# A change to a kernel

A Trainium2 kernel in raw Bass for eight cores. Each change is traced through the code before it is run; then its result is given, and at the end why.

## The inputs

From the reference program:

~~~python
kernel_name = 'mk_seq_postln_d1_jaxref_2048_4cf0e2'
def setup_inputs(seed: int = 0):
    np.random.seed(seed)
    _w = jnp.asarray
    def _L0_attn_setup():
        import jax, jax.numpy as jnp
        import numpy as np
        DIM = 2048
        H = 16
        KV = 4
        D = DIM // H
        G = H // KV
        ROPE_MAX = 2048
        def _rope_cache():
            inv_freq = 1.0 / 10000.0 ** (jnp.arange(0, D, 2, dtype=jnp.float32) / D)
            t = jnp.arange(ROPE_MAX, dtype=jnp.float32)
            freqs = jnp.einsum('i,j->ij', t, inv_freq)
            emb = jnp.concatenate([freqs, freqs], axis=-1)
            return (jnp.cos(emb)[None, None], jnp.sin(emb)[None, None])
        def _rotate_half(x):
            x1, x2 = jnp.split(x, 2, axis=-1)
            return jnp.concatenate([-x2, x1], axis=-1)
        key = jax.random.key(seed)
        ks = jax.random.split(key, 9)
        s = 0.02
        return {'x': jax.random.normal(ks[0], (2, 2048, DIM), dtype=jnp.float32), 'wq': jax.random.normal(ks[1], (DIM, DIM), dtype=jnp.float32) * s, 'bq': jax.random.normal(ks[2], (DIM,), dtype=jnp.float32) * s, 'wk': jax.random.normal(ks[3], (D * KV, DIM), dtype=jnp.float32) * s, 'bk': jax.random.normal(ks[4], (D * KV,), dtype=jnp.float32) * s, 'wv': jax.random.normal(ks[5], (D * KV, DIM), dtype=jnp.float32) * s, 'bv': jax.random.normal(ks[6], (D * KV,), dtype=jnp.float32) * s, 'wo': jax.random.normal(ks[7], (DIM, DIM), dtype=jnp.float32) * s, 'bo': jax.random.normal(ks[8], (DIM,), dtype=jnp.float32) * s}
    _L0_attn_in = _L0_attn_setup()
    def _L0_ffn_setup():
        import jax, jax.numpy as jnp
        import numpy as np
        QMAX = 127.0
        EPS = 1e-08
        def _quant_dequant(v, axis):
            scale = jnp.max(jnp.abs(v), axis=axis, keepdims=True) / QMAX
            scale = jnp.maximum(scale, EPS)
            q = jnp.clip(jnp.round(v / scale), -QMAX, QMAX)
            return q * scale
        def _ste(v, axis):
            return v + jax.lax.stop_gradient(_quant_dequant(v, axis) - v)
        key = jax.random.key(seed)
        k1, k2, k3 = jax.random.split(key, 3)
        H, I = (2048, 5632)
        x = jax.random.normal(k1, (4, 2048, H), dtype=jnp.float32)
        w_gate_up = jax.random.normal(k2, (2 * I, H), dtype=jnp.float32) * H ** (-0.5)
        w_down = jax.random.normal(k3, (H, I), dtype=jnp.float32) * I ** (-0.5)
        return {'x': x, 'w_gate_up': w_gate_up, 'w_down': w_down}
    _L0_ffn_in = _L0_ffn_setup()
    _d = {
        "L0_attn_x": _L0_attn_in["x"],
        "L0_attn_wq": _L0_attn_in["wq"],
        "L0_attn_bq": _L0_attn_in["bq"],
        "L0_attn_wk": _L0_attn_in["wk"],
        "L0_attn_bk": _L0_attn_in["bk"],
        "L0_attn_wv": _L0_attn_in["wv"],
        "L0_attn_bv": _L0_attn_in["bv"],
        "L0_attn_wo": _L0_attn_in["wo"],
        "L0_attn_bo": _L0_attn_in["bo"],
        "L0_ffn_w_gate_up": _L0_ffn_in["w_gate_up"],
        "L0_ffn_w_down": _L0_ffn_in["w_down"],
    }
    _x0 = _d["L0_attn_x"]
    _d["L0_attn_x"] = jax.random.normal(jax.random.fold_in(jax.random.key(seed), 1), (4, 4096, 2048), dtype=_x0.dtype)
    del _x0
    return _d
~~~

## The kernel

This version passes the check below. Parts that the changes do not touch are left out, as marked.

~~~python
import contextlib
import numpy as np
import ml_dtypes
import concourse.bass as bass
import concourse.mybir as mybir
from concourse.bass_utils import run_bass_kernel_spmd
F32 = mybir.dt.float32
BF16 = mybir.dt.bfloat16
F16 = mybir.dt.float16
I32 = mybir.dt.int32
AF = mybir.ActivationFunctionType
ALU = mybir.AluOpType
AX = mybir.AxisListType
# ... lines 14 to 16 left out
        self.S, self.C, self.I, self.H, self.KV, self.TG = (4096, 2048, 5632,
                                                            16, 4, 1024)
        self.T = self.S // 2
        self.D = 128
        self.NC = self.C // 128
# ... lines 22 to 24 left out
        self.NI = self.I // 128
        self.NT = self.T // 128
        self.G = self.H // self.KV
        self.NOB = self.C // 512
def host_consts(cfg):
    D, H, G, TG = cfg.D, cfg.H, cfg.G, cfg.TG
    half = D // 2
# ... lines 32 to 49 left out
def host_beta(cfg, core_half):
    NG, NS, T = cfg.NG, cfg.NS, cfg.T
# ... lines 52 to 70 left out
class Prog:
# ... lines 72 to 74 left out
    def op(self, eng, meth, *args, waits=(), inc=None, **kw):
# ... lines 76 to 78 left out
        self.ops[eng].append((meth, args, kw, tuple(waits), inc))
        return tot
    def wait(self, eng, sem, val):
        if val > 0:
            self.ops[eng].append(("__wait__", (sem, val), {}, (), None))
    def sem_inc(self, eng, sem, k=1):
        tot = sem.will(k)
        self.ops[eng].append(("__inc__", (sem, k), {}, (), None))
# ... lines 87 to 118 left out
def _build(cfg, collect=None, fix=None):
    nc = bass.Bass("TRN2", target_bir_lowering=False)
    S, T, C, I, H, KV, HD, TG = (cfg.S, cfg.T, cfg.C, cfg.I, cfg.H, cfg.KV,
                                cfg.D, cfg.TG)
    NC, NS, NG, NMIX, NI, NT, NOB, G4 = (cfg.NC, cfg.NS, cfg.NG, cfg.NMIX,
# ... lines 124 to 147 left out
    x2_d = dt("x2_d", [T, C], BF16, kind="Internal").ap()
    h_d = dt("h_d", [T // 512, 128, NI * 512], F32, kind="Internal").ap()
    w2T_d = dt("w2T_d", [NC, 128, I], BF16, kind="Internal").ap()
    P = Prog()
    es = contextlib.ExitStack()
    with es:
        _s = lambda nm: Sem(es, nc, nm)
        pe, ve, ac, gp, bar = (_s("pe"), _s("ve"), _s("ac"), _s("gp"),
                               _s("bar"))
        def V(meth, *a, w=(), **k):
            return (ve, P.op("vector", meth, *a, waits=w, inc=(ve, 1), **k))
        def A(out, in_, func, w=(), **k):
            k.setdefault("bias", 0.0)
            k.setdefault("scale", 1.0)
            return (ac, P.op("scalar", "activation", out, in_, func, waits=w,
                             inc=(ac, 1), **k))
        def M(meth, *a, w=(), last=False, **k):
            n = P.op("tensor", meth, *a, waits=w,
                     inc=(pe, 1) if last else None, **k)
            return (pe, n) if last else None
        def GO(meth, *a, w=(), **k):
            return (gp, P.op("gpsimd", meth, *a, waits=w, inc=(gp, 1), **k))
        def D(sem, out, in_, w=()):
            return (sem, P.op("sync", "dma_start", out=out, in_=in_, waits=w,
                              inc=(sem, 16)))
        def GD(sem, out, in_, w=()):
            return (sem, P.op("gpsimd", "dma_start", out=out, in_=in_,
                              waits=w, inc=(sem, 16)))
        def barrier():
            for eng in Prog.ENGS:
                P.sem_inc(eng, bar, 1)
            t = bar.n
            for eng in Prog.ENGS:
                P.wait(eng, bar, t)
        def bcast3(ap, n):
            return bass.AP(ap.tensor, ap.offset,
                           [[ap.ap[0][0], 128], [0, n], [1, ap.ap[-1][1]]])
        BASE = 16512
        R2 = 65536
        CO = 131072
        R3 = CO + 4960
        def at(name, off, cols, dtp):
            return nc.alloc_sbuf_tensor_at(name, [128, cols], dtp,
                                           offset=BASE + off)
        co = [CO]
        def const(name, cols, dtp, size):
            t = at(name, co[0], cols, dtp)
            co[0] += (cols * size + 31) // 32 * 32
            assert co[0] <= R3
            return t
        onesb = const("onesb", 128, BF16, 2)
        onesf32 = const("onesf32", 128, F32, 4)
        idf32 = const("idf32", 128, F32, 4)
        idf16 = const("idf16", 128, F16, 2)
        beta = const("beta_s", NG * NS, F32, 4)
        bqs = const("bqs", H, F32, 4)
        bk = const("bk_s", KV, F32, 4)
        kmx = const("kmx", KV * 8, F32, 4)
        k2m = const("k2m", KV, F32, 4)
        q2c = const("q2c", 4, F32, 4)
        betaM = [const(f"betaM{i}", NS, F32, 4) for i in range(2)]
        sx_all = const("sx_all", NT, F32, 4)
        s1a = const("s1a", 2 * NI, F32, 4)
        s2a = const("s2a", NC, F32, 4)
        sha = const("sha", NT, F32, 4)
        rra = const("rra", NT, F32, 4)
# ... lines 214 to 220 stand in the diff
              for i in range(2)]
        pV = nc.alloc_psum_tensor("pV", [128, 1024], F32)
        pM = nc.alloc_psum_tensor("pM", [128, 1024], F32)
        half = lambda t, i: t[:, i * 512:(i + 1) * 512]
        xo = at("xo", 0, 32768, BF16)
        k_fm = at("k_fm", R2, KV * S, BF16)
        v_tm = at("v_tm", R2 + 32768, NS * KVD, BF16)
        stg = [at(f"stg{i}", R3 + i * 8192, 2048, F32) for i in range(3)]
        wkb = at("wkb_s", R3 + 24576, 8192, BF16)
        wvb = at("wvb_s", R3 + 40960, 8192, BF16)
        bvb = at("bvb", R3 + 57344, KVD, F32)
        tree_s = [at(f"tree{i}", R3 + i * 4096, 2048, BF16) for i in range(4)]
        pvraw = at("pvraw", R3 + 16384, TG, F32)
        rcp = at("rcp", R3 + 20480, TG, F32)
        ato = [at(f"ato{i}", R3 + 24576 + i * 2048, TG, BF16)
               for i in range(2)]
        pring = at("pring", R3 + 28672, 12 * TG, BF16)
        wqb = [at("wq0", R3 + 59392, 2048, BF16),
               at("wq1", R3 + 53248, 2048, BF16)]
        qpre = at("qpre", R3 + 63488, TG, BF16)
        qh = [at("qh0", R3 + 65536, TG, BF16), at("qh1", R3 + 57344, TG, BF16)]
        sq = at("sq", R3 + 67584, TG, BF16)
        mask = at("mask_s", R3 + 69632, TG, BF16)
        rts = at("rts_s", R3 + 71680, H * HD, BF16)
        wo = at("wo_s", 0, NC * C, BF16)
        xqT = at("xqT", R2, NC * T, BF16)
        xt = [at(f"xt{i}", R3 + 28672 + i * 8192, C, F32) for i in range(2)]
        bob = at("bob", R3 + 45056, C, F32)
        ati = [at("ati0", R3 + 59392, 2048, BF16),
               at("ati1", R3 + 53248, 2048, BF16)]
        q16 = [at("q160", R3 + 63488, C, F16), at("q161", R3 + 67584, C, F16)]
        x2b = at("x2b", R3 + 71680, C, BF16)
        wraw = ([at("wraw0", R3, C, F32)] +
                [at(f"wraw{i}", (i - 1) * 8192, C, F32) for i in (1, 2, 3)])
        wq16 = [at("wqh0", R3 + 8192, C, F16), at("wqh1", R3 + 28672, C, F16)]
        wT = [[at("wT00", R3 + 12288, C, BF16), at("wT01", R3 + 16384, C, BF16)],
              [at("wT10", R3 + 32768, C, BF16), at("wT11", R3 + 36864, C, BF16)]]
        rowb = at("rowb", R3 + 20480, T, F32)
        hmax = at("hmax", R3 + 40960, T, F32)
        w2Ts = at("w2Ts", R3 + 49152, I, BF16)
        sg = [at(f"sgl{i}", R3 + 60416 + i * 2048, 512, F32) for i in range(2)]
        hab = [at(f"hab{i}", R3 + 64512 + i * 2048, 512, F32)
               for i in range(2)]
        hst = [at(f"hst{i}", R3 + 68608 + i * 2048, 512, F32)
               for i in range(4)]
        w2raw = at("w2raw", 24576, I, F32)
        w2q16 = at("w2q16", 47104, I, F16)
        gt = [at(f"gt{i}", 58368 + i * 2048, 512, F32) for i in range(2)]
        ldc = _s("ldc")
        t_ob = V("memset", onesb[:], 1.0)
        t_o = V("memset", onesf32[:], 1.0)
        t_c = V("memset", c1536[:], 1536.0)
        t_eps = V("memset", ceps[:], 1e-5)
        D(ldc, bk[:], bk_d)
        D(ldc, bqs[:], bq_d)
        D(ldc, beta[:], beta_d)
        n_c = D(ldc, bvb[:], bass.AP(bv_d.tensor, bv_d.offset,
                                     [[0, 128], [1, KVD]]))
        lst = [_s(f"lst{i}") for i in range(3)]
        lwq = [_s("lwq0"), _s("lwq1")]
        sc_n = 0
        st_free = {}
        def stage(src, cast_eng, dst, w=()):
            nonlocal sc_n
            i = sc_n % 3
            sc_n += 1
            ld = D(lst[i], stg[i][:], src,
# ... lines 288 to 313 left out
        n_id = D(ldr, idf16[:], idh_d)
# ... lines 315 to 323 left out
        banks = [half(pS[0], 0), half(pS[0], 1), half(pS[1], 0),
# ... lines 325 to 404 left out
        def q_pre(n):
            h = n % H
            qs[n] = A(qpre[:], pM[:], AF.Identity, bias=bqs[:, h:h + 1],
                      scale=128.0 ** -0.5, w=[q_mm[n], t_bq])
            m_free[0] = m_free[1] = [qs[n]]
        def q_rot(n):
            h = n % H
            tok = None
            for th in range(2):
                tok = M("matmul", half(pM, th), rts[:, h * 128:(h + 1) * 128],
                        qpre[:, th * 512:(th + 1) * 512], start=True,
                        stop=True, w=[qs[n], n_id] + m_free[th],
                        last=(th == 1))
# ... lines 418 to 445 left out
        for o in range(8):
# ... lines 447 to 452 left out
            if o == 0:
                bs = [(bn + i) % 6 for i in range(4)]
                tk = {}
# ... lines 456 to 496 left out
        t = V("tensor_reduce", k2m[:], kmx[:].rearrange("p (k o) -> p k o",
                                                        k=KV),
              axis=AX.X, op=ALU.max, w=[kmx_t])
# ... lines 500 to 514 left out
        def scores(k):
# ... lines 516 to 525 left out
            for th in range(2):
                s_tok[k] = M("matmul", half(pS[k % 2], th),
# ... lines 528 to 530 left out
                             last=(th == 1))
        def exps(k):
# ... lines 533 to 540 left out
            e_tok[k] = A(slot(k), pS[k % 2][:], AF.Exp,
                         bias=betaM[n % 2][:, kb:kb + 1], w=w)
# ... lines 543 to 632 left out
        def load_at(tt, w):
            g = tt // 8
            src = at_d[g].rearrange("h p t -> p h t")[
                :, :, (tt % 8) * 128:(tt % 8 + 1) * 128]
            at_ld[tt] = D(lat[tt % 2],
                          ati[tt % 2][:].rearrange("p (h t) -> p h t", t=128),
                          src, w=list(w) + [at_st[g * H + H - 2],
# ... lines 640 to 711 left out
        def transposes(srcs, first):
# ... lines 713 to 717 left out
            for j, s in enumerate(srcs):
                tok = M("transpose", ps[:, j * 128:(j + 1) * 128], s,
                        idf16[:], w=w if j == 0 else (),
                        last=(j == len(srcs) - 1))
            return b, ps, tok
        wld, quant_t, sc_t, rc_t = {}, {}, {}, {}
        wtr_t, wt_ev, mm_done = {}, {}, {}
# ... lines 725 to 748 left out
        def quant(r, w=()):
            if r >= 2 * NI:
                return
            b = qbuf(r)
            wl = list(w) + ([wtr_t[q_user[b]]] if b in q_user else [])
            quant_t[r] = A(wq16[b][:], wraw[rbuf(r)][:], AF.Identity,
                           bias=c1536[:], scale=qsc[:, 4 + r % 4:5 + r % 4],
                           w=[rc_t[r], t_c, wld[r]] + wl)
            q_user[b] = r
            if r >= 2:
                load_w(r + 4)
        def w_transposes(p, k, w=()):
            if not 0 <= p < NI:
                return
            r, hf = 2 * p + k // 2, k % 2
            b, ps, tok = transposes(
                [wq16[qbuf(r)][:, (hf * 8 + j) * 128:(hf * 8 + j + 1) * 128]
                 for j in range(8)], [quant_t[r], n_id])
            wtr_t[r] = tok
            t = V("tensor_scalar",
                  wT[p % 2][r % 2][:, hf * 1024:(hf + 1) * 1024], ps, 1536.0,
                  None, ALU.subtract,
                  w=[tok] + list(w) + ([mm_done[p - 2]] if p >= 2 else []))
            trb["ev"][b] = t
            wt_ev[p, k] = t
        xev = {}
        def x_transposes(tt):
            for hf in range(2):
                b, ps, tok = transposes(
                    [q16[tt % 2][:, (hf * 8 + j) * 128:(hf * 8 + j + 1) * 128]
                     for j in range(8)], [qx_t[tt], n_id])
                q16_rd[tt] = tok
                o = xqT[:, hf * 8 * T + tt * 128:]
                dst = bass.AP(o.tensor, o.offset,
                              [[o.ap[0][0], 128], [T, 8], [1, 128]])
                t = V("tensor_scalar", dst,
                      ps.rearrange("p (k c) -> p k c", k=8), 1536.0, None,
                      ALU.subtract, w=[tok])
                trb["ev"][b] = t
                xev[tt] = t
        def row_of(cols, dst, tmp, wcol, ps, wps):
            tr = None
            for j in range(4):
                t1 = V("tensor_scalar", tmp[:, j * 128:(j + 1) * 128],
                       onesf32[:], cols[j], None, ALU.mult,
                       w=[t_o] + (list(wcol) if j == 0 else []))
            for j in range(4):
                tr = M("transpose", ps[:, j * 128:(j + 1) * 128],
                       tmp[:, j * 128:(j + 1) * 128], idf32[:],
                       w=[t1, n_id] + list(wps) if j == 0 else (),
                       last=(j == 3))
            return tr, V("tensor_copy", dst, ps[:, 0:512], w=[tr])
        t_row, sx_t = {}, {}
        tr_prev = []
        def x_row(k, tmp, ps, w):
            nonlocal tr_prev
            tr, t_row[k] = row_of(
                [sx_all[:, k * 4 + j:k * 4 + j + 1] for j in range(4)],
                rowb[:, k * 512:(k + 1) * 512], tmp,
                [sx_t[k * 4 + 3]] + list(w) + tr_prev, ps,
                [pv_cp[NH - 1]] + tr_prev)
            tr_prev = [tr, t_row[k]]
        y_ev = {}
        rows_tmp = at("rows_tmp", R3 + 12288, 512, F32)
        load_xt(0)
        load_xt(1)
        for tt in range(NT):
            for ob in range(NOB):
                bank = banks[ob]
                tok = None
                w = [at_ld[tt], wo_ld]
                w += [y_ev[tt - 1, ob]] if tt else [e_tok[NK - 1],
                                                   e_tok[NK - 2]]
                for h in range(H):
                    tok = M("matmul", bank, ati[tt % 2][:, h * 128:(h + 1) * 128],
                            wo[:, h * C + ob * 512:h * C + (ob + 1) * 512],
                            start=(h == 0), stop=(h == H - 1),
                            w=w if h == 0 else (), last=(h == H - 1))
                y = xt[tt % 2]
                y_ev[tt, ob] = V("tensor_tensor",
                                 y[:, ob * 512:(ob + 1) * 512], bank,
                                 y[:, ob * 512:(ob + 1) * 512], ALU.add,
                                 w=[tok, xb_t[tt]])
                t = V("bn_stats", bst[:, ob * 6:(ob + 1) * 6],
                      y[:, ob * 512:(ob + 1) * 512], w=[y_ev[tt, ob]])
                if ob == 2:
                    if tt:
                        x_transposes(tt - 1)
                        if tt % 4 == 0:
                            x_row(tt // 4 - 1, rows_tmp, half(pV, 0),
                                  [norm_t[NH - 1]])
                    if tt == 14:
                        w_transposes(0, 0)
                        w_transposes(0, 1)
                    if tt == 15:
                        w_transposes(0, 2)
# ... lines 845 to 851 stand in the diff
            tn = V("tensor_scalar", y[:], y[:], lnst[:, 0:1], lnst[:, 3:4],
                   ALU.subtract, ALU.mult, w=[t])
            t = V("reduce_max", lnw[:, 0:1], y[:], axis=AX.X,
                  apply_absolute_value=True, w=[tn])
            sx_t[tt] = V("tensor_scalar", sx_all[:, tt:tt + 1], lnw[:, 0:1],
                         1.0 / 127.0, 1e-8, ALU.mult, ALU.max, w=[t])
            t = V("reciprocal", lnw[:, 1 + tt % 2:2 + tt % 2],
                  sx_all[:, tt:tt + 1],
                  w=[sx_t[tt]] + ([qx_t[tt - 2]] if tt >= 2 else []))
            qx_t[tt] = A(q16[tt % 2][:], y[:], AF.Identity, bias=c1536[:],
                         scale=lnw[:, 1 + tt % 2:2 + tt % 2],
                         w=[t, tn, t_c] +
                         ([q16_rd[tt - 2]] if tt >= 2 else []))
            x2c_t[tt] = A(x2b[:], y[:], AF.Identity,
                          w=[tn] + ([x2_st[tt - 1]] if tt else []))
            xt_free[tt] = [x2c_t[tt], qx_t[tt]]
            x2_st[tt] = D(sx2, x2_d[tt * 128:(tt + 1) * 128, :], x2b[:],
                          w=[x2c_t[tt]])
            if tt + 2 < NT:
                load_at(tt + 2, [wo_mm])
            load_xt(tt + 2)
            if tt == 0:
                sums(NH - 1)
                for part in range(4):
                    recip(NH - 1, part)
# ... lines 877 to 879 left out
            if tt == 13:
                absmax(0)
                quant(0)
                load_w(1)
            if tt == 14:
                absmax(1)
                quant(1)
        lw2 = _s("lw2")
        sp_w2 = _s("sp_w2")
        sp_h4 = [_s(f"sp_h{i}") for i in range(4)]
        w2ld, w2quant_t = {}, {}
        def load_w2(b):
            if b < NC:
                w2ld[b] = D(lw2, w2raw[:], w2_d[b * 128:(b + 1) * 128, :],
                            w=[w2quant_t[b - 1]] if b else [wo_mm])
# ... lines 895 to 899 left out
        xr = [xt_free[NT - 2][0], xt_free[NT - 1][0], x2_st[NT - 1]]
        t_hz = V("memset", hmax[:], 0.0, w=xr + [(gp, gp.n)])
        w2rc, w2tr, w2store = {}, {}, {}
        def w2_absmax(b, part):
            q = qsc[:, 8 + part:9 + part]
            HI = I // 2
            t = V("reduce_max", q, w2raw[:, part * HI:(part + 1) * HI],
                  axis=AX.X, apply_absolute_value=True, w=[w2ld[b]])
            if part:
                t = V("tensor_tensor", qsc[:, 10:11], qsc[:, 8:9],
                      qsc[:, 9:10], ALU.max, w=[t])
                t = V("tensor_scalar", s2a[:, b:b + 1], qsc[:, 10:11],
                      1.0 / 127.0, 1e-8, ALU.mult, ALU.max, w=[t])
                w2rc[b] = V("reciprocal", qsc[:, 11:12], s2a[:, b:b + 1],
                            w=[t] + ([w2quant_t[b - 1]] if b else []))
        def w2_quant(b):
            w2quant_t[b] = A(w2q16[:], w2raw[:], AF.Identity, bias=c1536[:],
                             scale=qsc[:, 11:12],
                             w=[w2rc[b], w2ld[b]] +
                             ([w2tr[b - 1]] if b else []))
            load_w2(b + 1)
        def w2_batch(b, j):
            n = min(8, NI - j * 8)
            bk, ps, tok = transposes(
                [w2q16[:, (j * 8 + i) * 128:(j * 8 + i + 1) * 128]
                 for i in range(n)], [w2quant_t[b]])
            w2tr[b] = tok
            w = [tok]
            if j == 0:
                w += [w2store[b - 1]] if b else [wo_mm, q16_rd[NT - 1]]
            t = V("tensor_scalar", w2Ts[:, j * 1024:j * 1024 + n * 128],
                  ps[:, 0:n * 128], 1536.0, None, ALU.subtract, w=w)
            trb["ev"][bk] = t
            if j == (NI - 1) // 8:
                w2store[b] = D(sp_w2, w2T_d[b], w2Ts[:], w=[t])
# ... lines 935 to 951 stand in the diff
                         ALU.mult,
                         w=[silu_t[s], sc_t[2 * p + 1]] +
                         ([hs_t[s - 4], hmo[s - 4]] if s >= 4 else
                          xr + tr_prev + [q16_rd[NT - 1]]))
            hs_t[s] = D(sp_h4[s % 4], h_d[k][:, p * 512:(p + 1) * 512],
                        hst[s % 4][:], w=[stt_t[s]])
            ab_t = A(hab[s % 2][:], hst[s % 4][:], AF.Abs,
                     w=[stt_t[s]] + ([hmo[s - 2]] if s >= 2 else []))
            hm_t[k] = V("tensor_tensor", hmax[:, k * 512:(k + 1) * 512],
# ... lines 961 to 968 stand in the diff
            elif s == 1:
                absmax(3)
                quant(3, xr)
            elif s == 2:
                w_transposes(1, 0, xr)
                w_transposes(1, 1)
                quant(4)
# ... lines 976 to 987 stand in the diff
                absmax(2 * (p + 2))
            if k == 3:
                absmax(2 * (p + 2) + 1)
            if s >= 1:
                finish_h(s - 1)
            wm = [wt_ev[p, 1], wt_ev[p, 3], t_row.get(k, t_hz)]
            if s >= 3:
                wm.append(stt_t[s - 3])
            else:
                wm += [y_ev[NT - 1, 3], t_row[2 if s == 0 else 3]]
            if p == 0:
                wm.append(xev[k * 4 + 3])
            tok = None
            for gu in range(2):
                for c in range(NC):
                    tok = M("matmul", pGU[s % 3][:, gu * 512:(gu + 1) * 512],
                            wT[p % 2][gu][:, c * 128:(c + 1) * 128],
                            xqT[:, c * T + k * 512:c * T + (k + 1) * 512],
                            start=(c == 0), stop=(c == NC - 1),
                            w=wm if gu == 0 and c == 0 else (),
                            last=(c == NC - 1))
            if k == 3:
                mm_done[p] = tok
            if s == 0:
                x_transposes(NT - 1)
                x_row(3, hst[0], half(pV, 0), xr + [q16_rd[NT - 1]])
            gt_t[s] = V("tensor_tensor", gt[s % 2][:], pGU[s % 3][:, 0:512],
                        rowb[:, k * 512:(k + 1) * 512], ALU.mult,
                        w=[tok] + ([silu_t[s - 2]] if s >= 2 else []))
            silu_t[s] = A(sg[s % 2][:], gt[s % 2][:], AF.Silu,
# ... lines 1018 to 1198 stand in the diff
            P.wait("sync", so_[i], so_[i].n)
        blk = es.enter_context(nc.Block())
        @blk.sync
        def _(e):
            P.replay("sync", e, nc, collect, fix)
        @blk.tensor
        def _(e):
            P.replay("tensor", e, nc, collect, fix)
        @blk.vector
        def _(e):
            P.replay("vector", e, nc, collect, fix)
        @blk.scalar
        def _(e):
            P.replay("scalar", e, nc, collect, fix)
        @blk.gpsimd
        def _(e):
            P.replay("gpsimd", e, nc, collect, fix)
    return nc
def build(cfg):
    m = {}
    _build(cfg, collect=m)
    return _build(cfg, fix=m)
def make_in_maps(cfg, x, wq, bq_, wk, bk_, wv, bv_, wo, bo_, w1, w2,
                 n_cores=8):
    consts = host_consts(cfg)
# ... lines 1224 to 1229 left out
    shared = dict(
        wqb=cc(f(wq).T.reshape(16, 128, cfg.H, cfg.D).transpose(2, 1, 0, 3)
# ... lines 1232 to 1234 left out
        bqT=cc(f(bq_).reshape(cfg.H, cfg.D).T),
        bkT=cc(f(bk_).reshape(cfg.KV, cfg.D).T),
# ... lines 1237 to 1239 left out
    for c in range(n_cores):
        b, hf = divmod(c, 2)
        r = hf * cfg.T
        xrot = np.roll(x[b], -r, axis=0)
        xb = xrot.reshape(8, 512, 4, 4, 128).transpose(0, 2, 4, 3, 1)
        in_maps.append(dict(shared, xb=cc(xb.reshape(8, 4, 128, 2048)),
                            x_own=cc(x[b, r:r + cfg.T]),
                            beta=host_beta(cfg, hf)))
    return in_maps
def kernel(L0_attn_x, L0_attn_wq, L0_attn_bq, L0_attn_wk, L0_attn_bk,
# ... lines 1250 to 1257 left out
    res = run_bass_kernel_spmd(nc, in_maps, core_ids=list(range(8)))
    B = x.shape[0]
    outs = np.empty((B, cfg.S, cfg.C), dtype=np.float32)
    for c in range(8):
        b, half = divmod(c, 2)
        outs[b, half * cfg.T:(half + 1) * cfg.T] = res.results[c]["out"]
    return outs
~~~

## The check

Each version is built for the chip and then run in the instruction-level simulator with its race detector on. The run must end, and the outputs must be finite and agree with the reference within bounds. A version can fail by a data race, a semaphore race, a deadlock, NaN or inf, wrong values, a read of memory that it has not written, or a refusal by the build. The simulator fills memory that was never written with NaN and refuses most reads of bytes that still belong to an earlier tile.

## Change 1, to the kernel above

~~~diff
--- before.py
+++ after.py
@@ -214,7 +214,7 @@
         qsc = const("qsc", 16, F32, 4)
         c1536 = const("c1536", 1, F32, 4)
         ceps = const("ceps", 1, F32, 4)
-        bst = const("bst", 24, F32, 4)
+        bst = const("bst", 96, F32, 4)
         lnst = const("lnst", 8, F32, 4)
         lnw = const("lnw", 8, F32, 4)
         pS = [nc.alloc_psum_tensor(f"pS{i}", [128, 1024], F32)
@@ -845,7 +845,8 @@
                         w_transposes(0, 3)
             wo_mm = tok
             t = V("bn_aggr", lnst[:, 0:2],
-                  bst[:].rearrange("p (a b) -> p a b", b=6), w=[t])
+                  bst[:, 0:24].rearrange("p (a b) -> p a b", b=6),
+                  w=[t])
             t = A(lnst[:, 2:3], lnst[:, 1:2], AF.Sqrt, bias=ceps[:],
                   w=[t, t_eps])
             t = V("reciprocal", lnst[:, 3:4], lnst[:, 2:3], w=[t])
@@ -935,17 +936,17 @@
         NST = 4 * NI
         w2plan = {}
         for b in range(NC):
-            s0 = (NST - 14) * b // NC
+            s0 = (NST - 24) * b // NC
             for i, f in enumerate(
                     [lambda b=b: w2_absmax(b, 0), lambda b=b: w2_absmax(b, 1),
                      lambda b=b: w2_quant(b)] +
                     [lambda b=b, j=j: w2_batch(b, j)
                      for j in range((NI + 7) // 8)]):
-                w2plan.setdefault(s0 + 4 + i, []).append(f)
+                w2plan.setdefault(s0 + 4 + i + (i > 2), []).append(f)
         silu_t, gt_t, stt_t, hm_t, hs_t, hmo = {}, {}, {}, {}, {}, {}
         pGU = [pS[0], pS[1], pV]
         def finish_h(s):
-            p, k = divmod(s, 4)
+            p, k = steps[s]
             stt_t[s] = V("scalar_tensor_tensor", hst[s % 4][:],
                          pGU[s % 3][:, 512:1024],
                          s1a[:, 2 * p + 1:2 * p + 2], sg[s % 2][:], ALU.mult,
@@ -961,8 +962,138 @@
                         hab[s % 2][:], hmax[:, k * 512:(k + 1) * 512],
                         ALU.max, w=[ab_t, hm_t.get(k, t_hz)])
             hmo[s] = hm_t[k]
+        HI2 = NI // 2
+        HW = HI2 * 128
+        MAGIC = 12582912.0
+        lsl = [_s(f"lsl{i}") for i in range(3)]
+        lhr = [_s("lhr0"), _s("lhr1")]
+        lx2 = [_s(f"lx2{i}") for i in range(6)]
+        so_ = [_s(f"so{i}") for i in range(4)]
+        slab = [at("slab0", 0, HI2 * 512, BF16),
+                at("slab1", R2, HI2 * 512, BF16),
+                at("slab2", R2 + 22528, HI2 * 512, BF16)]
+        hraw = [at("hraw0", 24576, HW, F32), at("hraw1", 35840, HW, F32)]
+        hq = [[at(f"hq{i}{j}", o, HW, BF16) for j, o in enumerate(oo)]
+              for i, oo in enumerate(((47104, R3), (52736, R3 + 5632),
+                                      (R3 + 49152, R3 + 28672),
+                                      (R3 + 54784, R3 + 34304),
+                                      (R2 + 45056, R2 + 50688)))]
+        x2c = [at(f"x2c{i}", 58368 + i * 1024, 512, BF16) for i in range(6)]
+        rtmp = at("rtmp", 22528, 512, F32)
+        yt = [at(f"yt{i}", o, C, F32)
+              for i, o in enumerate((R2 + 56320, R3 + 12288, R3 + 60416,
+                                     R3 + 40960))]
+        s2row = at("s2row", R3 + 68608, C, F32)
+        pY = banks
+        pX = [half(pM, 0), half(pM, 1)]
+        seq = [(tg, ob, hf) for tg in range(NT // 4) for ob in range(NOB)
+               for hf in range(2)]
+        sl_ld, sl_free = {}, {}
+        def load_slab(n, w=()):
+            if n >= len(seq):
+                return
+            _, ob, hf = seq[n]
+            w = list(w) + ([sl_free[n - 3]] if n >= 3 else [])
+            for b in range(4):
+                sl_ld[n] = D(lsl[n % 3],
+                             slab[n % 3][:, b * HW:(b + 1) * HW],
+                             w2T_d[ob * 4 + b][:, hf * HW:(hf + 1) * HW],
+                             w=w if b == 0 else ())
+        hseq = [(tg * 4 + j, hf) for tg in range(NT // 4) for hf in range(2)
+                for j in range(4)]
+        hr_ld, hr_free = {}, {}
+        def load_h(n, w=()):
+            if n >= 2 * NT:
+                return
+            tt, hf = hseq[n]
+            src = h_d[tt // 4].rearrange("p (i t) -> p i t", t=512)
+            hr_ld[n] = D(lhr[n % 2],
+                         hraw[n % 2][:].rearrange("p (i t) -> p i t", t=128),
+                         src[:, hf * HI2:(hf + 1) * HI2,
+                             (tt % 4) * 128:(tt % 4 + 1) * 128],
+                         w=list(w) + ([hr_free[n - 2]] if n >= 2 else []))
+        t_rr, t_sh = {}, {}
+        px_free = [[], []]
+        tmp_rd = []
+        def h_scale(g4):
+            px = pX[0]
+            tk = None
+            for j in range(4):
+                tt = g4 * 4 + j
+                tk = M("transpose", px[:, j * 128:(j + 1) * 128],
+                       hmax[:, tt * 128:(tt + 1) * 128], idf32[:],
+                       w=[hm_t[g4]] + px_free[0] if j == 0 else (),
+                       last=(j == 3))
+            c0, c1 = g4 * 4, g4 * 4 + 4
+            t = V("tensor_reduce", qsc[:, 0:4],
+                  px[:, 0:512].rearrange("p (k c) -> p k c", k=4), axis=AX.X,
+                  op=ALU.max, w=[tk] + [t_rr[g] for g in t_rr])
+            px_free[0] = [t]
+            t = V("tensor_tensor", qsc[:, 4:8], qsc[:, 0:4],
+                  sx_all[:, c0:c1], ALU.mult, w=[t])
+            t = V("tensor_scalar", sha[:, c0:c1], qsc[:, 4:8], 1.0 / 127.0,
+                  1e-8, ALU.mult, ALU.max, w=[t])
+            t = V("reciprocal", qsc[:, 8:12], sha[:, c0:c1], w=[t])
+            t_sh[g4] = V("tensor_tensor", rra[:, c0:c1], qsc[:, 8:12],
+                         sx_all[:, c0:c1], ALU.mult, w=[t])
+        def scale_row(cols, dst, w):
+            nonlocal tmp_rd
+            t1 = None
+            for j in range(4):
+                t1 = V("tensor_scalar", rtmp[:, j * 128:(j + 1) * 128],
+                       onesf32[:], cols[j], None, ALU.mult,
+                       w=[t_o] + list(w) + tmp_rd if j == 0 else ())
+            tr = None
+            for j in range(4):
+                tr = M("transpose", pX[1][:, j * 128:(j + 1) * 128],
+                       rtmp[:, j * 128:(j + 1) * 128], idf32[:],
+                       w=[t1, n_id] + px_free[1] if j == 0 else (),
+                       last=(j == 3))
+            tmp_rd = [tr]
+            t = V("tensor_copy", dst, pX[1], w=[tr])
+            px_free[1] = [t]
+            return t
+        def h_row(g4):
+            t_rr[g4] = scale_row(
+                [rra[:, g4 * 4 + j:g4 * 4 + j + 1] for j in range(4)],
+                rowb[:, g4 * 512:(g4 + 1) * 512], [t_sh[g4], quant_t[87]])
+        hq_t, hq_rd = {}, {}
+        def quant_h(n, w=()):
+            if n >= 2 * NT:
+                return
+            tt, hf = hseq[n]
+            hr = hraw[n % 2]
+            t = V("tensor_tensor",
+                  hr[:].rearrange("p (i t) -> p i t", t=128),
+                  hr[:].rearrange("p (i t) -> p i t", t=128),
+                  bcast3(rowb[:, tt * 128:(tt + 1) * 128], HI2),
+                  ALU.mult, w=[hr_ld[n], t_rr[tt // 4]])
+            hr_free[n] = V("tensor_scalar", hq[tt % 5][hf][:], hr[:], MAGIC,
+                           MAGIC, ALU.add, ALU.subtract,
+                           w=[t] + list(w) +
+                           ([hq_rd[tt - 5, hf]] if tt >= 5 else []))
+            hq_t[tt, hf] = hr_free[n]
+            load_h(n + 2)
+        def ffn2_early(e):
+            if e == 0:
+                load_slab(0, [quant_t[87], w2store[NC - 1]])
+            if e == 3:
+                w = [hs_t[s] for s in range(NST - 9, NST - 5)]
+                w += [hs_t[s] for s in range(NST - 13, NST - 9)]
+                load_h(0, w + [w2quant_t[NC - 1]])
+                load_h(1)
+                h_scale(0)
+            if e == 4:
+                h_row(0)
+            if e in (5, 6, 7):
+                quant_h(e - 5, [w2tr[NC - 1], w2store[NC - 1]])
+        steps = [divmod(i, 4) for i in range(NST)]
+        L = NI - 1
+        steps[-8:] = [(L - 1, 0), (L - 1, 1), (L, 0), (L, 1),
+                      (L - 1, 2), (L, 2), (L - 1, 3), (L, 3)]
         for s in range(NST):
-            p, k = divmod(s, 4)
+            p, k = steps[s]
+            e = s - (NST - 8)
             if s == 0:
                 absmax(2)
                 quant(2)
@@ -976,12 +1107,19 @@
             elif s == 3:
                 w_transposes(1, 2)
                 w_transposes(1, 3)
-            else:
+            elif e < 0:
                 if k == 2:
                     quant(2 * (p + 2))
                 if k == 0:
                     quant(2 * (p + 1) + 1)
                 w_transposes(p + 1, k)
+            elif e == 0:
+                quant(2 * L + 1)
+                w_transposes(L, 0)
+                w_transposes(L, 1)
+            elif e == 1:
+                w_transposes(L, 2)
+                w_transposes(L, 3)
             for f in w2plan.get(s, ()):
                 f()
             if k == 1:
@@ -1018,181 +1156,110 @@
                           scale=s1a[:, 2 * p:2 * p + 1],
                           w=[gt_t[s], sc_t[2 * p]] +
                           ([stt_t[s - 2]] if s >= 2 else []))
+            if e >= 0:
+                ffn2_early(e)
         finish_h(NST - 1)
-        for i in range(4):
-            P.wait("sync", sp_h4[i], sp_h4[i].n)
-        P.wait("sync", sp_w2, sp_w2.n)
-        P.wait("vector", ve, ve.n)
-        P.wait("scalar", ac, ac.n)
-        P.wait("tensor", pe, pe.n)
-        barrier()
-        HI2 = NI // 2
-        lsl = [_s(f"lsl{i}") for i in range(3)]
-        lhr = [_s("lhr0"), _s("lhr1")]
-        lx2 = [_s("lx20"), _s("lx21")]
-        so_ = [_s(f"so{i}") for i in range(4)]
-        slab = [at(f"slab{i}", i * 22528, HI2 * 512, BF16) for i in range(3)]
-        hq = [at(f"hq{i}", 67584 + i * 11264, I, BF16) for i in range(5)]
-        x2t_ = [at("x2s0", 123904, C, BF16), at("x2s1", R3 + 16384, C, BF16)]
-        yt = [at(f"yt{i}", R3 + o, C, F32)
-              for i, o in enumerate((0, 8192, 49152, 57344))]
-        hraw = [at("hraw0", R3 + 28672, I // 2, F32),
-                at("hraw1", R3 + 65536, I // 2, F32)]
-        pY = [half(pS[0], 0), half(pS[0], 1), half(pS[1], 0), half(pS[1], 1),
-              half(pV, 0), half(pV, 1)]
-        pX = [half(pM, 0), half(pM, 1)]
-        MAGIC = 12582912.0
-        seq = [(tg, ob, hf) for tg in range(NT // 4) for ob in range(NOB)
-               for hf in range(2)]
-        sl_ld, sl_free = {}, {}
-        def load_slab(n):
-            if n >= len(seq):
-                return
-            _, ob, hf = seq[n]
-            w = [sl_free[n - 3]] if n >= 3 else []
-            for b in range(4):
-                sl_ld[n] = D(lsl[n % 3],
-                             slab[n % 3][:, b * HI2 * 128:(b + 1) * HI2 * 128],
-                             w2T_d[ob * 4 + b][:, hf * HI2 * 128:
-                                               (hf + 1) * HI2 * 128],
-                             w=w if b == 0 else ())
-        hr_ld, hr_free = {}, {}
-        def load_h(n):
-            if n >= 2 * NT:
-                return
-            tt, hf = divmod(n, 2)
-            src = h_d[tt // 4].rearrange("p (i t) -> p i t", t=512)
-            hr_ld[n] = D(lhr[n % 2],
-                         hraw[n % 2][:].rearrange("p (i t) -> p i t", t=128),
-                         src[:, hf * HI2:(hf + 1) * HI2,
-                             (tt % 4) * 128:(tt % 4 + 1) * 128],
-                         w=[hr_free[n - 2]] if n >= 2 else ())
-        load_h(0)
-        load_h(1)
-        load_slab(0)
-        load_slab(1)
+        ffn1_mm = tok
+        h_all = [hs_t[s] for s in range(NST - 4, NST)]
+        load_slab(1, [ffn1_mm])
         load_slab(2)
-        t_rr = {}
-        tr_last = []
-        for g4 in range(NT // 4):
-            px = pX[0]
-            tk = None
-            for j in range(4):
-                tt = g4 * 4 + j
-                tk = M("transpose", px[:, j * 128:(j + 1) * 128],
-                       hmax[:, tt * 128:(tt + 1) * 128], idf32[:],
-                       w=([tr_last[1]] if tr_last else []) if j == 0 else (),
-                       last=(j == 3))
-            c0, c1 = g4 * 4, g4 * 4 + 4
-            t = V("tensor_reduce", qsc[:, 0:4],
-                  px[:, 0:512].rearrange("p (k c) -> p k c", k=4), axis=AX.X,
-                  op=ALU.max, w=[tk])
-            tl = t
-            t = V("tensor_tensor", qsc[:, 4:8], qsc[:, 0:4],
-                  sx_all[:, c0:c1], ALU.mult, w=[t])
-            t = V("tensor_scalar", sha[:, c0:c1], qsc[:, 4:8], 1.0 / 127.0,
-                  1e-8, ALU.mult, ALU.max, w=[t])
-            t = V("reciprocal", qsc[:, 8:12], sha[:, c0:c1], w=[t])
-            t = V("tensor_tensor", rra[:, c0:c1], qsc[:, 8:12],
-                  sx_all[:, c0:c1], ALU.mult, w=[t])
-            tr, t_rr[g4] = row_of(
-                [rra[:, c0 + j:c0 + j + 1] for j in range(4)],
-                rowb[:, g4 * 512:(g4 + 1) * 512], yt[0],
-                [t] + tr_last, pX[1], tr_last)
-            tr_last = [tr, tl, t_rr[g4]]
-        t_s2 = {}
-        for g4 in range(NOB):
-            tr, t_s2[g4] = row_of(
-                [s2a[:, g4 * 4 + j:g4 * 4 + j + 1] for j in range(4)],
-                hmax[:, g4 * 512:(g4 + 1) * 512], yt[0], tr_last,
-                pX[1], tr_last)
-            tr_last = [tr, t_s2[g4]]
-        hq_t = {}
-        hq_rd = {}
-        def quant_h(tt):
-            for hf in range(2):
-                n = 2 * tt + hf
-                hr = hraw[n % 2]
-                t = V("tensor_tensor",
-                      hr[:].rearrange("p (i t) -> p i t", t=128),
-                      hr[:].rearrange("p (i t) -> p i t", t=128),
-                      bcast3(rowb[:, tt * 128:(tt + 1) * 128], HI2),
-                      ALU.mult, w=[hr_ld[n], t_rr[tt // 4]])
-                hr_free[n] = V("tensor_scalar",
-                               hq[tt % 5][:, hf * HI2 * 128:
-                                          (hf + 1) * HI2 * 128], hr[:], MAGIC,
-                               MAGIC, ALU.add, ALU.subtract,
-                               w=[t] + ([hq_rd[tt - 5]] if tt >= 5 else []))
-                hq_t[tt] = hr_free[n]
-                load_h(n + 2)
+        quant_h(3)
+        quant_h(4, [wtr_t[86], quant_t[87]])
+        quant_h(5)
+        quant_h(6, [ffn1_mm])
+        quant_h(7)
+        xseq = [(tg * 4 + j, ob) for tg in range(NT // 4)
+                for ob in range(NOB) for j in range(4)]
         x2_ld, x2_free = {}, {}
-        def load_x2(tt):
-            if tt < NT:
-                x2_ld[tt] = D(lx2[tt % 2], x2t_[tt % 2][:],
-                              x2_d[tt * 128:(tt + 1) * 128, :],
-                              w=[x2_free[tt - 2]] if tt >= 2 else ())
-        load_x2(0)
-        load_x2(1)
-        for tt in range(5):
-            quant_h(tt)
-        ev_t, out_t, ev_n = {}, {}, 0
-        y_free = {}
-        def layer_norm(tt, w):
+        def load_x2(n):
+            if n < len(xseq):
+                tt, ob = xseq[n]
+                x2_ld[n] = D(lx2[n % 6], x2c[n % 6][:],
+                             x2_d[tt * 128:(tt + 1) * 128,
+                                  ob * 512:(ob + 1) * 512],
+                             w=[x2_free[n - 6]] if n >= 6 else [ffn1_mm])
+        for n in range(6):
+            load_x2(n)
+        ev_t, y_free, bn_t, t_s2 = {}, {}, {}, {}
+        xn = 0
+        qn = 8
+        def evict(tt, ob, bank, tok):
+            nonlocal xn
+            y = yt[tt % 4][:, ob * 512:(ob + 1) * 512]
+            w = [tok, t_s2[ob]]
+            if ob == 0:
+                w += [y_free[tt - 4]] if tt >= 4 else h_all + px_free[0]
+            t = V("scalar_tensor_tensor", y, bank, sha[:, tt:tt + 1],
+                  s2row[:, ob * 512:(ob + 1) * 512], ALU.mult, ALU.mult, w=w)
+            ev = t
+            t = V("tensor_tensor", y, y, x2c[xn % 6][:], ALU.add,
+                  w=[t, x2_ld[xn]])
+            x2_free[xn] = t
+            load_x2(xn + 6)
+            xn += 1
+            c = (tt % 4) * 24 + ob * 6
+            bn_t[tt] = V("bn_stats", bst[:, c:c + 6], y, w=[t])
+            return ev
+        def layer_norm(tt):
             y = yt[tt % 4]
-            t = V("tensor_tensor", y[:], y[:], x2t_[tt % 2][:], ALU.add,
-                  w=[x2_ld[tt]] + w)
-            x2_free[tt] = t
-            load_x2(tt + 2)
-            for j in range(4):
-                t1 = V("bn_stats", bst[:, j * 6:(j + 1) * 6],
-                       y[:, j * 512:(j + 1) * 512], w=[t])
-            t1 = V("bn_aggr", lnst[:, 0:2],
-                   bst[:].rearrange("p (a b) -> p a b", b=6), w=[t1])
-            t2 = A(lnst[:, 2:3], lnst[:, 1:2], AF.Sqrt, bias=ceps[:],
-                   w=[t1, t_eps])
-            t3 = V("reciprocal", lnst[:, 3:4], lnst[:, 2:3], w=[t2])
-            t4 = V("tensor_scalar", y[:], y[:], lnst[:, 0:1], lnst[:, 3:4],
-                   ALU.subtract, ALU.mult, w=[t3])
+            c = (tt % 4) * 24
+            l = lnst[:, (tt % 2) * 4:(tt % 2 + 1) * 4]
+            t = V("bn_aggr", l[:, 0:2],
+                  bst[:, c:c + 24].rearrange("p (a b) -> p a b", b=6),
+                  w=[bn_t[tt]] + ([y_free[tt - 2]] if tt >= 2 else []))
+            t = A(l[:, 2:3], l[:, 1:2], AF.Sqrt, bias=ceps[:], w=[t, t_eps])
+            t = V("reciprocal", l[:, 2:3], l[:, 2:3], w=[t])
+            t = V("scalar_tensor_tensor", l[:, 3:4], l[:, 0:1], -1.0,
+                  l[:, 2:3], ALU.mult, ALU.mult, w=[t])
+            t = A(y[:], y[:], AF.Identity, bias=l[:, 3:4], scale=l[:, 2:3],
+                  w=[t])
             y_free[tt] = D(so_[tt % 4], out_d[tt * 128:(tt + 1) * 128, :],
-                           y[:], w=[t4])
+                           y[:], w=[t])
+        ev_n = 0
         for n, (tg, ob, hf) in enumerate(seq):
             for t4 in range(4):
                 tt = tg * 4 + t4
                 bank = pY[(ev_n + t4) % 6]
                 w = [sl_ld[n]] if t4 == 0 else []
+                if ob == 0:
+                    w.append(hq_t[tt, hf])
                 if hf == 0:
-                    if ob == 0:
-                        w.append(hq_t[tt])
                     if ev_n + t4 >= 6:
                         w.append(ev_t[ev_n + t4 - 6])
+                    else:
+                        w += [stt_t[NST - 1], stt_t[NST - 2], stt_t[NST - 3]]
                 tok = None
                 for i in range(HI2):
-                    ii = hf * HI2 + i
                     o = slab[n % 3][:, i * 128:]
                     mv = bass.AP(o.tensor, o.offset,
-                                 [[o.ap[0][0], 128], [HI2 * 128, 4], [1, 128]])
+                                 [[o.ap[0][0], 128], [HW, 4], [1, 128]])
                     tok = M("matmul", bank,
-                            hq[tt % 5][:, ii * 128:(ii + 1) * 128], mv,
+                            hq[tt % 5][hf][:, i * 128:(i + 1) * 128], mv,
                             start=(hf == 0 and i == 0),
                             stop=(hf == 1 and i == HI2 - 1),
                             w=w if i == 0 else (), last=(i == HI2 - 1))
                 if t4 == 3:
                     sl_free[n] = tok
                     load_slab(n + 3)
+                if ob == NOB - 1:
+                    hq_rd[tt, hf] = tok
                 if hf == 1:
-                    ev_t[ev_n + t4] = V(
-                        "scalar_tensor_tensor",
-                        yt[t4][:, ob * 512:(ob + 1) * 512], bank,
-                        sha[:, tt:tt + 1], hmax[:, ob * 512:(ob + 1) * 512],
-                        ALU.mult, ALU.mult,
-                        w=[tok, t_s2[ob]] +
-                        ([y_free[tt - 4]] if tt >= 4 and ob == 0 else
-                         tr_last))
-                    if ob == NOB - 1:
-                        hq_rd[tt] = tok
-                        if tt + 5 < NT:
-                            quant_h(tt + 5)
-                        layer_norm(tt, [ev_t[ev_n + t4]])
+                    ev_t[ev_n + t4] = evict(tt, ob, bank, tok)
+                if ob == NOB - 1 and tg + 1 < NT // 4:
+                    quant_h(qn)
+                    qn += 1
+                if ob == NOB - 1 and hf == 1:
+                    layer_norm(tt)
+                if n == 0:
+                    if t4 < 3:
+                        h_scale(t4 + 1)
+                        h_row(t4 + 1)
+                if n == 0 and t4 == 3:
+                    for g4 in range(NOB):
+                        t_s2[g4] = scale_row(
+                            [s2a[:, g4 * 4 + j:g4 * 4 + j + 1]
+                             for j in range(4)],
+                            s2row[:, g4 * 512:(g4 + 1) * 512], h_all)
             if hf == 1:
                 ev_n += 4
         for i in range(4):
~~~

### Trace

1. The diff in order:
- `bst` grows from 24 to 96 columns, and the first `bn_aggr` reads `bst[:, 0:24]`.
- `w2plan` uses `NST - 24`, and batches shift one step.
- `finish_h` takes `(p, k)` from `steps`.
- The second FFN's buffers, `load_slab`, `load_h`, `h_scale`, `h_row` and `quant_h` move before the loop, the buffers mostly with new addresses.
- The last eight steps are reordered, and `ffn2_early` runs in them.
- The waits and `barrier()` between phases go. `x2` is loaded in 512-column chunks. Layer norm ends on ScalarE.

2. Constants. With NG = 2 and NS = 32, the sizes up to `rra` sum to 2944 bytes. `qsc` 64, `c1536` 32, `ceps` 32, `bst` 384, `lnst` 32 and `lnw` 32 give 3520, below 4960. The highest new buffer, `s2row`, ends at R3+76800, as `hst` and mask-side buffers did: 16512+131072+4960+76800 = 229344, under 229376.

3. `w2plan`. b=15: s0 = 152*15//16 = 142, so absmax at 146 and 147, quant at 148, batches at 150 to 155. Spacing is 9 or 10, so batch 5 of b (s0+13) can share a step with `w2_absmax(b+1, 0)`. That reads `w2raw` after `w2ld[b+1]`, which waits `w2quant_t[b]`. The next `w2_quant` is built at s0+15 or later, after `w2tr[b]` is final. Closed.

4. Reordered steps: (42,0),(42,1),(43,0),(43,1),(42,2),(43,2),(42,3),(43,3), s = 168 to 175. Is each wT ready? s=166 quants 86. s=168 quants 87 and transposes (43,0),(43,1), both from row 86. s=169 does the two from row 87. Evictions into `wT[1]` wait `mm_done[41]`, set at s=167. `wT[0]` holds p=42 and has no later writer until `yt1`. Step 170 waits `wt_ev[43,1]` and `wt_ev[43,3]`. Closed.

5. Early `h_scale(0)` at s=171. `finish_h(170)`, the last k=0 step, was emitted just before, and the transposes wait `hm_t[0]`. Do `pX` banks still hold weight transposes? Their last evictions are VectorE work from s=169, below `hm_t[0]` in the `ve` count. `qsc[:, 4:8]` was read by `quant(87)` on ScalarE. `hm_t[0]` waits `ab_t`, a later ScalarE count. Closed.

6. `h_row(0)` at s=172 overwrites `rowb[:, 0:512]`. The last `gt_t` with k=0 is s=170; k=1, 2, 3 use other columns. The copy waits `tr`, which waits a VectorE token later than that read. `rtmp` 22528..24576 lies in `wraw3`, and `quant_t[87]` is waited. Closed.

7. DRAM without the barrier. `load_h(0)` waits stores 163 to 170, covering all four `sp_h4` semaphores, and k=0 finishes with store 170. `load_h(4)` (tt 0, hf 1) thus sees p=42 and 43. `load_h(8)` wants `h_d[1]`: it waits `hr_free[6]`, and VectorE waited `hs_t[171]` inside `stt_t[175]`. `load_h(12)` and later follow evictions that waited `h_all`. `w2T_d` is read after `w2store[15]`. `x2_d` stores were waited through `xr`. The Trainium skill's DMA page says only a full completion semaphore orders two DMAs; each of these chains has one.

8. First writes into old space:
- `slab0` 0..22528 over `wraw1..3`: waits `quant_t[87]`.
- `hraw` 24576..47104 over `w2raw`: waits `w2quant_t[15]`.
- `hq[0][0]`, `hq[1][0]` over `w2q16`: `w2tr[15]`. `hq[2][0]`, `hq[3][0]` over `w2Ts`: `w2store[15]`.
- `hq[0][1]`, `hq[1][1]` at R3..R3+11264 over `wraw0` and `wqh0`: `quant_t[87]`, `wtr_t[86]`.
- `hq[2][1]`, `hq[3][1]` over `wqh1`, `wT10`, `wT11`: `ffn1_mm`.
- slabs 1 and 2, `hq[4]` and `yt0` tile R2..R2+64512 inside `xqT`, after `ffn1_mm`.

9. `x2c[0..3]` cover `gt` 58368..62464, yet `load_x2` waits only `ffn1_mm`, and `gt_t[175]` writes `gt[1]` after that very matmul. Is this a race? The sync queue already holds the store from `finish_h(175)`, whose wait is `stt_t[175]`; that waits `silu_t[175]`, the last reader of `gt`. The x2 loads are issued later on the same queue, so that wait has passed. Closed by the earlier wait.

10. `s2row` over `hst`: `scale_row` waits `h_all`, and `hm_t` waited the Abs reads. `yt2` over `sg` and `hab`: their last readers are VectorE ops below `t_s2`. `yt3` over `hmax`: `px_free[0]` at n=1 is the reduce after `h_scale(3)`, run at n=0, t4=2. Closed.

11. `quant_h` indices. n=8 at tg 0, ob 3, hf 0, t4 0 is (4,0), free. n=9 is (5,0), needing `hq_rd[0,0]`, set one pass before. n=12 is (4,1); n=13 is (5,1), needing `hq_rd[0,1]`, set. At tg 1, n=16 is (8,0) needing `hq_rd[3,0]`, and n=17 needs `hq_rd[4,0]`, set at t4=0. The total is 8+24 = 32. `load_h(n+2)` finds `hr_free[n]`.

12. Matmul banks. Evictions 0 to 5 wait `stt_t[173..175]`, which cover pV, pS0 and pS1 (s%3 = 2, 0, 1). Afterwards `ev_t[-6]` is waited. The tail of the `banks` list is left out; `% 6` fits six banks. Each accumulation spans hf 0 and 1 with one `start`; the interposed transposes write pM only.

13. Evictions and norm. `xseq` order (tg, ob, j) equals eviction order, and each of six chunks has its own semaphore and reuse wait. `bst` slot tt%4 is rewritten only after `y_free[tt-4]`. `lnst` slot tt%2 waits `y_free[tt-2]`, after the ScalarE reads. l3 = -mean*rstd, and Identity gives y*rstd - mean*rstd, the same value as before; the [P,1] scale and bias are legal in SBUF. The out DMA waits the activation.

14. Deadlock: every wait names a token produced earlier in emission order, so the queues cannot form a cycle.

15. Nothing found breaks. The riskiest access is `load_x2` over `gt`, closed by the `w=[stt_t[s]]` of the last `hs_t` store on the same queue. The forecast is a pass, with residual risk in the omitted lines.

Verdict before the run: it passes the check (chance of passing: 83 in 100).

### Result

The version passed the check. It also gave the right result on a Trainium2 chip.

## Why change 1 passed

A near version read memory that it had not written, or went out of bounds:

~~~text
RuntimeError: Attempt to read data for sbuf tensor bst_63 (id: 26) accessed memory that's partially uninitialized
~~~

From that version to this one:

~~~diff
--- before.py
+++ after.py
@@ -846,5 +846,6 @@
             wo_mm = tok
             t = V("bn_aggr", lnst[:, 0:2],
-                  bst[:].rearrange("p (a b) -> p a b", b=6), w=[t])
+                  bst[:, 0:24].rearrange("p (a b) -> p a b", b=6),
+                  w=[t])
             t = A(lnst[:, 2:3], lnst[:, 1:2], AF.Sqrt, bias=ceps[:],
                   w=[t, t_eps])
~~~

The widening of `bst` from 24 to 96 columns could most easily have broken the kernel at a reader that is otherwise unchanged. The new second-FFN code needs four slots of 24 columns, `c = (tt % 4) * 24 + ob * 6`. In the earlier layer-norm loop, however, `bn_stats` writes only `bst[:, ob * 6:(ob + 1) * 6]` for `ob` 0 to 3, which is columns 0 to 23. No printed line writes columns 24 to 95 before the first `bn_aggr`.

The near version kept `bst[:].rearrange("p (a b) -> p a b", b=6)`, which was complete at 24 columns. At 96 columns it takes in sixteen groups of six, twelve of them unwritten. The simulator stopped with `bst_63` "partially uninitialized". The only differing lines are the read that is now `bst[:, 0:24]`, so that slice is what keeps the aggregate on the four written groups. In the second FFN, `bst[:, c:c + 24]` follows `bn_t[tt]`, after all four groups of that slot are written.

The deciding rule, that every byte a `bn_aggr` reads must have been written, comes from the stated check and the message. The write ranges come from the code. The passing version also gave the right result on a chip. The near version on a chip: not run.

The trace in hindsight. The forecast was right, but no step tested the first `bn_aggr` against the columns written. Step 1 listed the slice and step 2 only sized the buffer; step 13 covered the later `bst` slots.

Step 2, "as `hst` and mask-side buffers did": `hst` ends at R3+76800, but `mask` ends at R3+71680 and `rts` at R3+75776.

Step 11, "set one pass before": `hq_rd[0,0]` is set in the same (ob 3, hf 0) pass, at t4=0, one t4 trip earlier.

Step 12, "Evictions 0 to 5 wait `stt_t[173..175]`": the first matmuls into those six banks carry that wait.

Steps 2, 5 and 12 lean on left-out lines (NG and NS, transpose banks, the tail of `banks`). The pass settles those doubts for this version.

To carry over. When a change enlarges a scratch buffer to hold several slots, list every whole-buffer read such as `bst[:]`, and check that the columns it now covers are all written before that read.
